# A change to a kernel

A Trainium2 kernel in raw Bass. Each change is traced through the code before it is run; then its result is given, and at the end why.

## The inputs

From the reference program:

~~~python
kernel_name = 'mk_hybrid_d1_jaxref_r8_40dc5c'
~~~

The reference program's inputs, by name, type and shape:

~~~text
L0_attn_a_x: float32 [2, 1024, 128]
L0_attn_a_W: float32 [384, 128]
L0_attn_a_b: float32 [384]
L0_attn_b_norm_w: float32 [128]
L0_attn_b_w_q: float32 [128, 1024]
L0_attn_b_w_k: float32 [128, 1024]
L0_attn_b_w_v: float32 [128, 1024]
L0_attn_b_w_out: float32 [1024, 128]
L0_attn_b_scorer_w: float32 [128, 1]
L0_attn_b_scorer_b: float32 [1]
L0_ffn_weight_q: int8 [128, 128]
L0_ffn_weight_scale: float32 [128]
L0_ffn_bias: float32 [128]
~~~

## The kernel

This version passes the check below. Parts that the changes do not touch are left out, as marked.

~~~python
from contextlib import ExitStack
import concourse.bass as bass
from concourse import mybir
F32 = mybir.dt.float32
BF16 = mybir.dt.bfloat16
I32 = mybir.dt.int32
U32 = mybir.dt.uint32
ALU = mybir.AluOpType
ACT = mybir.ActivationFunctionType
X = mybir.AxisListType.X
P = 128
BATCH, SEQ, DIM = 2, 1024, 128
TILES = SEQ // P
NT = BATCH * TILES
BANK = 512
HEADS_A, HD_A = 16, 8
QUAD = 4
GROUPS = HEADS_A // QUAD
PARTS = 3
ROWS = PARTS * PARTS * HD_A
MROWS = ROWS + PARTS
BIG = -1.0e30
MAGIC = 1.5 * 2.0 ** 23
HEADS_B, HD_B = 16, 64
PAIRS = HEADS_B // 2
PICKED = 32
KEYS = P + PICKED
MAX_UNITS = []
for _t in range(TILES):
    _n = QUAD if _t < 2 else (2 if _t < 4 else 1)
    MAX_UNITS += [(_t, h, _n) for h in range(0, QUAD, _n)]
MAX_SLOTS = len(MAX_UNITS) + 1
PROB_GROUPS = []
for _c in range(SEQ // BANK):
    for _j in range(4 * (_c + 1)):
        _lo = max(BANK * _c, P * _j)
        _w = BANK * (_c + 1) - _lo
        PROB_GROUPS.append((_c, _j, _lo, _w, max(1, min(QUAD, BANK // _w))))
PROB_UNITS = []
for _g, (_c, _j, _lo, _w, _n) in enumerate(PROB_GROUPS):
    PROB_UNITS += [(_g, h, _n) for h in range(0, QUAD, _n)]
NG, NU = len(PROB_GROUPS), len(PROB_UNITS)
DIAG = [_j * P >= BANK * _c for _c, _j, *_ in PROB_GROUPS]
UNITS_OF = [[u for u, x in enumerate(PROB_UNITS) if x[0] == g] for g in range(NG)]
MASKED = [u for u, x in enumerate(PROB_UNITS) if DIAG[x[0]]]
def order_of_step():
    cols = [(PROB_GROUPS[g][3]) * n for g, _, n in PROB_UNITS]
    total, at, items, done = sum(cols), 0, [], []
    for u, c in enumerate(cols):
        items.append((at / total + SCORE_LAG, 0, "score", u))
        at += c
        done.append(at / total)
    for g in range(NG):
        items.append((done[UNITS_OF[g][-1]] + SCORE_LAG + WEIGH_LAG, 1, "weigh", g))
    at = 0
    for k in range(MAX_SLOTS):
        items.append((MAX_SHARE * at / total + (TURN_LAG if k == len(MAX_UNITS) else 0), 2, "max", k))
        at += P * (MAX_UNITS[k][0] + 1) * MAX_UNITS[k][2] if k < len(MAX_UNITS) else 0
    return [(what, n) for _, _, what, n in sorted(items)]
SCORE_LAG = 0.04
WEIGH_LAG = 0.05
TURN_LAG = 0.08
MAX_SHARE = 0.82
STEP = order_of_step()
PROB_SLOTS = NU // 2
SCORE_BANKS = 3
def last_in_bank(u):
    bank = u % SCORE_BANKS
    if u >= SCORE_BANKS:
        return u - SCORE_BANKS
    return max(v for v in range(2 * NU) if v % SCORE_BANKS == bank) - 2 * NU
def make_identity(pool, tile, made):
    pool.memset(tile[:], 0.0).then_inc(made, 1)
    pool.wait_ge(made, 1)
    pool.affine_select(out=tile[:], in_=tile[:], compare_op=ALU.not_equal, fill=1.0, base=0,
                       pattern=[[-1, P]], channel_multiplier=1).then_inc(made, 1)
def over(ap, shape):
    return ap.to_broadcast(shape)
class Chain:
    def __init__(self, engine, sem):
        self.engine, self.sem, self.done = engine, sem, 0
    def __call__(self, instruction):
        instruction.then_inc(self.sem, 1)
        self.done += 1
        self.engine.wait_ge(self.sem, self.done)
def build(nc, x, w, b, norm_w, w_q, w_k, w_v, w_out, scorer_w, scorer_b, ffn_w, ffn_s, ffn_b, out):
# ... lines 87 to 93 stand in the diff
            return whole.enter_context(nc.sbuf_tensor(name, shape, dt))
        PS = whole.enter_context(nc.psum_tensor("PS", [P, 8, BANK], F32))
        xs = keep("xs", [P, BATCH, TILES, DIM], F32)
# ... lines 97 to 109 stand in the diff
        def sem(name):
            return ctx.enter_context(nc.semaphore(name))
        wsb = sb("wsb", [P, 3, P], F32)
        wT = sb("wT", [P, 3, P], F32)
# ... lines 114 to 127 stand in the diff
        dve_chain = sem("dve_chain")
        centred, squared, varied, rooted, normed = (sem(n) for n in ("centred", "squared", "varied", "rooted", "normed"))
        wT_ready, wT_copied, hT_ready, hT_copied = (sem(n) for n in ("wT_ready", "wT_copied", "hT_ready", "hT_copied"))
        q_ready, q_taken, k_ready, k_taken, v_ready, v_taken = (
            sem(n) for n in ("q_ready", "q_taken", "k_ready", "k_taken", "v_ready", "v_taken"))
# ... lines 133 to 139 stand in the diff
            for i in range(BATCH):
                sp.dma_start(xs[:, i], xv[:, i]).then_inc(x_in[i], 16)
            sp.dma_start(wsb[:], w.rearrange("(r p) c -> p r c", p=P)).then_inc(w_in, 16)
            for r in range(2):
                sp.dma_start(bcol[:, r:r + 1], b[P * r:P * (r + 1)].rearrange("(h d) -> d h", d=HD_A)[:, :, None],
                             allow_slow_non_contiguous=True).then_inc(w_in, 16)
            sp.dma_start(bvrow[:], over(b[2 * P:3 * P][None], [P, P])).then_inc(w_in, 16)
# ... lines 147 to 163 stand in the diff
            make_identity(pool, identb, idb_made)
            pool.memset(causal[:], 0.0).then_inc(causal_made, 1)
            pool.wait_ge(causal_made, 1)
            pool.affine_select(out=causal[:], in_=causal[:], compare_op=ALU.is_ge, fill=BIG, base=0,
                               pattern=[[-1, P]], channel_multiplier=1).then_inc(causal_made, 1)
# ... lines 169 to 186 stand in the diff
                    dve.wait_ge(q_ready, 2 * i + k + 1)
                    dve.tensor_scalar(qk[:, 0, i, BANK * k:BANK * (k + 1)], PS[:, 5, :], bcol[:, 0:1],
                                      float(HD_A) ** -0.5, ALU.add, ALU.mult).then_inc(q_taken, 1)
                dve.wait_ge(hi_made[0], 2 * i + 1)
                dve.tensor_tensor(rest[:, 0, i], qk[:, 0, i], parts[:, 0, 0, i], ALU.subtract).then_inc(rest_made[0], 1)
                if i == 0:
                    dve.wait_ge(va_made, 2)
                    dve.wait_ge(w_in, 64)
                for t in range(TILES):
                    if t % 4 == 0:
                        dve.wait_ge(v_ready, 2 * i + t // 4 + 1)
                    dve.tensor_tensor(va[:, i, :, t, :, 0:HD_A],
                                      PS[:, 7, P * (t % 4):P * (t % 4 + 1)].rearrange("p (g h d) -> p g h d", g=GROUPS, h=QUAD),
                                      bvrow[:].rearrange("p (g h d) -> p g h d", g=GROUPS, h=QUAD), ALU.add).then_inc(v_taken, 1)
                dve.wait_ge(rest_made[0], i + 1)
                dve.wait_ge(hi_made[0], 2 * i + 2)
                dve.tensor_tensor(parts[:, 0, 2, i], rest[:, 0, i], parts[:, 0, 1, i], ALU.subtract).then_inc(lo_made[0], 1)
        @block.scalar
        def _(act):
            act.wait_ge(wT_ready, 1)
            for r in range(2):
                act.activation(wT[:, r].rearrange("p (d h) -> p d h", d=HD_A),
                               PS[:, 0, P * r:P * (r + 1)].rearrange("p (h d) -> p d h", d=HD_A), ACT.Copy).then_inc(wT_copied, 1)
# ... lines 210 to 216 stand in the diff
                    act.activation(hT[:, i, BANK * k:BANK * (k + 1)], PS[:, 1 + 2 * i + k, :], ACT.Copy).then_inc(hT_copied, 1)
            for i in range(BATCH):
                for k in range(2):
                    act.wait_ge(k_ready, 2 * i + k + 1)
                    act.activation(qk[:, 1, i, BANK * k:BANK * (k + 1)], PS[:, 6, :], ACT.Identity,
                                   bias=bcol[:, 1:2]).then_inc(k_taken, 1)
                for side, taken in ((1, k_taken), (0, q_taken)):
                    act.wait_ge(taken, 2 * (i + 1))
                    act.activation(parts[:, side, 0, i], qk[:, side, i], ACT.Copy).then_inc(hi_made[side], 1)
                for side in (1, 0):
                    act.wait_ge(rest_made[side], i + 1)
                    act.activation(parts[:, side, 1, i], rest[:, side, i], ACT.Copy).then_inc(hi_made[side], 1)
        @block.tensor
        def _(pe):
            pe.wait_ge(w_in, 64)
            pe.wait_ge(id_made, 2)
            for r in range(3):
                mm = pe.transpose(PS[:, 0, P * r:P * (r + 1)], wsb[:, r], ident[:])
            mm.then_inc(wT_ready, 1)
            for i in range(BATCH):
                pe.wait_ge(normed, i + 1)
                for t in range(TILES):
                    mm = pe.transpose(PS[:, 1 + 2 * i + t // 4, P * (t % 4):P * (t % 4 + 1)], xn[:, i, t], ident[:])
                    if t % 4 == 3:
                        mm.then_inc(hT_ready, 1)
            pe.wait_ge(wT_copied, 3)
            for i in range(BATCH):
                for k in range(2):
                    n = 2 * i + k
                    pe.wait_ge(hT_copied, n + 1)
                    pe.wait_ge(q_taken, n)
                    pe.matmul(PS[:, 5, :], wT[:, 0], hT[:, i, BANK * k:BANK * (k + 1)], start=True, stop=True).then_inc(q_ready, 1)
                    pe.wait_ge(k_taken, n)
                    pe.matmul(PS[:, 6, :], wT[:, 1], hT[:, i, BANK * k:BANK * (k + 1)], start=True, stop=True).then_inc(k_ready, 1)
                    pe.wait_ge(v_taken, 4 * n)
                    for t in range(4):
                        mm = pe.matmul(PS[:, 7, P * t:P * (t + 1)], hT[:, i, BANK * k + P * t:BANK * k + P * (t + 1)], wT[:, 2],
                                       start=True, stop=True)
                    mm.then_inc(v_ready, 1)
def layer_norm(dve, chain, src, xc, sq, dst, st, i, centred, squared, varied, rooted, normed):
    chain(dve.tensor_reduce(st[0], src, X, ALU.add))
    chain(dve.tensor_scalar(st[1], st[0], 1.0 / DIM, None, ALU.mult))
    dve.tensor_tensor(xc, src, over(st[1][:, :, None], [P, TILES, DIM]), ALU.subtract).then_inc(centred, 1)
    dve.wait_ge(squared, i + 1)
    chain(dve.tensor_reduce(st[3], sq, X, ALU.add))
    dve.tensor_scalar(st[2], st[3], 1.0 / DIM, 1e-5, ALU.mult, ALU.add).then_inc(varied, 1)
    dve.wait_ge(rooted, i + 1)
    chain(dve.reciprocal(st[0], st[2]))
    dve.tensor_tensor(dst, xc, over(st[0][:, :, None], [P, TILES, DIM]), ALU.mult).then_inc(normed, 1)
def layer_norm_act(act, xc, sq, var, i, centred, squared, varied, rooted):
    act.wait_ge(centred, i + 1)
# ... lines 268 to 283 stand in the diff
        neg = sb("neg", [P, 2, QUAD, TILES], F32)
# ... lines 285 to 291 stand in the diff
        max_scored, max_drained, neg_chain = sem("max_scored"), sem("max_drained"), sem("neg_chain")
        parts_ready = sem("parts_ready")
        scored, exped, masked, summed = sem("scored"), sem("exped"), sem("masked"), sem("summed")
        o_copied = sem("o_copied")
        sp_met, pool_met = sem("sp_met"), sem("pool_met")
        o_out = [sem(f"o_out{i}") for i in range(2)]
        block = ctx.enter_context(nc.Block())
        CREDIT = SCORE_BANKS
        MCREDIT = 2
        START = 1
        LOADS = (PARTS + 1) * 16
        q_rows = q_dram.rearrange("c (d h) b t -> (c d) h b t", h=HEADS_A)
        k_rows = k_dram.rearrange("a c (d h) b t -> (a c d) h b t", h=HEADS_A)
        def load_stacks(eng, i, par, qbuf, kbuf, done):
            for a in range(PARTS):
                n = PARTS * HD_A
# ... lines 308 to 325 stand in the diff
                for h in range(QUAD):
                    n = PARTS * TILES
                    sp.dma_start(q2[ROWS:MROWS, par, h], nT[n * h:n * (h + 1), par]).then_inc(rows_loaded[par], 16)
            load_rows(0, 0)
            def step(i, par, more_max, more_prob):
                q = i * 2 + par
                if more_max:
                    sp.wait_ge(max_scored, q * MAX_SLOTS + MAX_SLOTS)
                    sp.sem_inc(sp_met, 1)
                    load_stacks(sp, i + 1, par, q1, k1, max_loaded[par])
                if more_prob:
                    sp.wait_ge(summed, q * NG + START)
                    sp.sem_inc(sp_met, 1)
                    load_stacks(sp, i + par, 1 - par, q2, k2, prob_loaded[1 - par])
                    load_v(sp, i + par, 1 - par)
                for c in range(2):
                    if c == 1 and more_prob:
                        load_rows(i + par, 1 - par)
                    sp.wait_ge(o_copied, q * 2 + c + 1 + START)
                    sp.sem_inc(sp_met, 1)
                    sp.dma_start(o_dram[par, bass.ds(i, 1), :, BANK * c:BANK * (c + 1)].rearrange("g p n -> p (g n)"),
                                 ob[:, c]).then_inc(o_out[c], 16)
            with sp.Fori(0, GROUPS - 1) as i:
                step(i, 0, True, True)
                step(i, 1, True, True)
            step(GROUPS - 1, 0, False, True)
            step(GROUPS - 1, 1, False, False)
            for c in range(2):
# ... lines 354 to 362 stand in the diff
                    g, h0, nh = PROB_UNITS[u]
                    w = PROB_GROUPS[g][3]
                    s = (NU * par + u) % PROB_SLOTS
                    pool.wait_ge(exped, i * (2 * NU) + NU * par + u + 1 + CREDIT)
                    pool.sem_inc(pool_met, 1)
                    v = probs[:, s, 0:nh * w].rearrange("p (h w) -> p h w", h=nh)[:, :, 0:P]
                    pool.affine_select(out=v, in_=v, compare_op=ALU.is_ge, fill=zero, base=0,
                                       pattern=[[0, nh], [1, P]], channel_multiplier=-1).then_inc(masked, 1)
            with pool.Fori(0, GROUPS - 1) as i:
                step(i, 0)
                step(i, 1)
            step(GROUPS - 1, 0)
            step(GROUPS - 1, 1)
        @block.vector
        def _(dve):
            dve.sem_inc(max_drained, MCREDIT)
            def maxima(i, par):
                q = i * 2 + par
                for k, (t, h0, nh) in enumerate(MAX_UNITS):
                    s = (MAX_SLOTS * par + k) % 2
                    w = P * (t + 1)
                    if w <= BANK:
                        per = min(nh, BANK // w) if t < 2 else 1
                        src = PS[:, 2 * s:2 * s + nh // per, 0:per * w]
                        src = src.rearrange("p b (h w) -> p (b h) w", w=w) if nh // per == 1 or per * w == BANK else src
                    else:
                        src = PS[:, 2 * s:2 * s + 2, :].rearrange("p b n -> p (b n)")[:, 0:w][:, None]
                    dve.wait_ge(max_scored, q * MAX_SLOTS + k + 1)
                    dve.tensor_reduce(neg[:, par, h0:h0 + nh, t], src, X, ALU.max, negate=True).then_inc(max_drained, 1)
                dve.wait_ge(max_drained, q * MAX_SLOTS + MAX_SLOTS - 1 + MCREDIT)
                np_ = nparts[:, par]
                dve.tensor_copy(np_[:, :, 0], neg[:, par]).then_inc(neg_chain, 1)
                dve.wait_ge(neg_chain, q * 4 + 1)
                dve.tensor_tensor(nrest[:, par], neg[:, par], np_[:, :, 0], ALU.subtract).then_inc(neg_chain, 1)
                dve.wait_ge(neg_chain, q * 4 + 2)
                dve.tensor_copy(np_[:, :, 1], nrest[:, par]).then_inc(neg_chain, 1)
                dve.wait_ge(neg_chain, q * 4 + 3)
                dve.tensor_tensor(np_[:, :, 2], nrest[:, par], np_[:, :, 1], ALU.subtract).then_inc(neg_chain, 1)
                s = (MAX_SLOTS * par + MAX_SLOTS - 1) % 2
                dve.wait_ge(max_scored, q * MAX_SLOTS + MAX_SLOTS)
                dve.wait_ge(rows_loaded[par], i * 64 + 16 * START)
                dve.tensor_copy(nT[:, par], PS[0:96, 2 * s, 0:P // 2].bitcast(BF16)).then_inc(parts_ready, 1)
                dve.wait_ge(parts_ready, q + 1)
                dve.sem_inc(max_drained, 1)
            maxima(0, 0)
            with dve.Fori(0, GROUPS - 1) as i:
                maxima(i, 1)
                maxima(i + 1, 0)
            maxima(GROUPS - 1, 1)
        @block.scalar
        def _(act):
            act.sem_inc(exped, CREDIT)
            act.sem_inc(o_copied, START)
            def step(i, par):
                q = i * 2 + par
                for u, (g, h0, nh) in enumerate(PROB_UNITS):
                    w = PROB_GROUPS[g][3]
                    at = NU * par + u
                    if at >= PROB_SLOTS:
                        act.wait_ge(summed, i * (2 * NG) + NG * ((at - PROB_SLOTS) // NU) + PROB_UNITS[(at - PROB_SLOTS) % NU][0] + 1 + START)
                    else:
                        act.wait_ge(summed, i * (2 * NG) + START)
                    act.wait_ge(scored, i * (2 * NU) + at + 1)
                    act.activation(probs[:, at % PROB_SLOTS, 0:nh * w], PS[:, 4 + at % SCORE_BANKS, 0:nh * w],
                                   ACT.Exp).then_inc(exped, 1)
                    if u == UNITS_OF[4][3]:
                        copy_out(i, par, 0)
                copy_out(i, par, 1)
            def copy_out(i, par, c):
                q = i * 2 + par
                act.wait_ge(o_out[c], q * 16 + 16 * START)
                act.wait_ge(summed, q * NG + (4 if c == 0 else NG) + START)
                act.activation(ob[:, c], PS[:, 7, :], ACT.Copy).then_inc(o_copied, 1)
            with act.Fori(0, GROUPS - 1) as i:
                step(i, 0)
                step(i, 1)
            step(GROUPS - 1, 0)
            step(GROUPS - 1, 1)
        @block.tensor
        def _(pe):
            pe.sem_inc(summed, START)
            def maximum(i, par, k):
# ... lines 445 to 449 left out
                if k == MAX_SLOTS - 1:
                    pe.wait_ge(neg_chain, q * 4 + 4)
                    pe.transpose(PS[0:96, 2 * s, 0:P // 2].bitcast(BF16),
                                 nparts[:, par].rearrange("p h c t -> p (h c t)"), identb[:]).then_inc(max_scored, 1)
# ... lines 454 to 456 left out
                for n in range(nh):
# ... lines 458 to 463 left out
                    for bank, at, s0, ws in pieces:
                        last = s0 + ws == w
                        mm = pe.matmul(PS[:, bank, at:at + ws], q1[:, par, h, P * t:P * (t + 1)],
                                       k1[:, par, h, s0:s0 + ws], start=True, stop=not last)
                        if last:
                            mm = pe.matmul(PS[:, bank, at + ws - P:at + ws], identb[:], causal[:], start=False, stop=True)
                mm.then_inc(max_scored, 1)
            def score(i, par, u):
# ... lines 472 to 474 left out
                if u == 0:
                    pe.wait_ge(prob_loaded[par], (i + 1) * (LOADS + 16))
                    pe.wait_ge(rows_loaded[par], (i + 1) * 64 + 16 * START)
                pe.wait_ge(exped, i * (2 * NU) + last_in_bank(at) + 1 + CREDIT)
                for n in range(nh):
                    mm = pe.matmul(PS[:, 4 + at % SCORE_BANKS, n * w:(n + 1) * w], k2[:, par, h0 + n, P * j:P * (j + 1)],
                                   q2[:, par, h0 + n, lo:lo + w], start=True, stop=True)
                mm.then_inc(scored, 1)
            def weigh(i, par, g):
# ... lines 484 to 492 left out
                for h in range(QUAD):
                    u = UNITS_OF[g][h // per]
                    s = (NU * par + u) % PROB_SLOTS
                    mm = pe.matmul(PS[32 * h:32 * (h + 1), 7, lo - BANK * c:BANK], vb[:, par, j, h],
# ... lines 497 to 509 left out
            with pe.Fori(0, GROUPS - 1) as i:
                step(i, 0, True)
                step(i, 1, True)
            step(GROUPS - 1, 0, True)
            step(GROUPS - 1, 1, False)
def gather_a(nc, PS, xs, ident, o_dram):
    with ExitStack() as ctx:
        def sb(name, shape, dt):
            return ctx.enter_context(nc.sbuf_tensor(name, shape, dt))
        def sem(name):
            return ctx.enter_context(nc.semaphore(name))
        oT = sb("oT", [P, BATCH, GROUPS, SEQ], F32)
        y = sb("y", [P, BATCH, TILES, DIM], F32)
# ... lines 523 to 525 left out
        block = ctx.enter_context(nc.Block())
        @block.sync
        def _(sp):
            for i in range(BATCH):
                sp.dma_start(oT[:, i], o_dram[i].rearrange("g p n -> p g n")).then_inc(o_in[i], 16)
        @block.tensor
        def _(pe):
            for i in range(BATCH):
                pe.wait_ge(o_in[i], 16)
                for t in range(TILES):
# ... lines 536 to 538 left out
                    for g in range(GROUPS):
                        mm = pe.transpose(PS[:, n % 8, P * g:P * (g + 1)], oT[:, i, g, P * t:P * (t + 1)], ident[:])
                    mm.then_inc(turned, 1)
        @block.vector
        def _(dve):
            for n in range(NT):
# ... lines 545 to 548 left out
                dve.tensor_tensor(y[:, n // TILES, n % TILES].rearrange("p (h d) -> p h d", d=HD_A), bank[:, :, 0:HD_A],
                                  over(inv[:, n, :, None], [P, HEADS_A, HD_A]), ALU.mult).then_inc(scaled, 1)
        @block.gpsimd
        def _(pool):
            for n in range(NT):
                pool.wait_ge(scaled, n + 1)
                i, t = n // TILES, n % TILES
                pool.tensor_tensor(xs[:, i, t], xs[:, i, t], y[:, i, t], ALU.add).then_inc(added, 1)
def ffn(nc, PS, xs, identb, wq, ws, wb, out):
    with ExitStack() as ctx:
        def sb(name, shape, dt):
            return ctx.enter_context(nc.sbuf_tensor(name + ("_2" if out is not None else "_1"), shape, dt))
        def sem(name):
            return ctx.enter_context(nc.semaphore(name + ("_2" if out is not None else "_1")))
        shape = [P, BATCH, TILES, DIM]
# ... lines 564 to 568 left out
        xc, sq, xn = sb("fxc", shape, F32), sb("fsq", shape, F32), sb("fxn", shape, F32)
        st = sb("fst", [P, 4, BATCH, TILES], F32)
        amax = sb("amax", [P, 4, BATCH, TILES], F32)
        xq = sb("xq", shape, BF16)
        xqT = sb("xqT", [P, BATCH, SEQ], BF16)
        acc = sb("acc", shape, F32)
        w_in = sem("fw_in")
        dve_chain = sem("fdve_chain")
        centred, squared, varied, rooted, normed = (sem(n) for n in ("fcentred", "fsquared", "fvaried", "frooted", "fnormed"))
# ... lines 578 to 581 left out
        block = ctx.enter_context(nc.Block())
        @block.sync
        def _(sp):
            sp.dma_start(w64[:].rearrange("p c w -> p (c w)"), wq.bitcast(I32)).then_inc(w_in, 16)
            sp.dma_start(wsrow[:], over(ws[None], [P, P])).then_inc(w_in, 16)
            sp.dma_start(brow[:], over(wb[None], [P, P])).then_inc(w_in, 16)
            if out is not None:
                for i in range(BATCH):
                    sp.wait_ge(added, i + 1)
                    sp.dma_start(out[:, i], xs[:, i]).then_inc(stored, 16)
                sp.wait_ge(stored, 16 * BATCH)
        @block.vector
        def _(dve):
            chain = Chain(dve, dve_chain)
            for i in range(BATCH):
                layer_norm(dve, chain, xs[:, i], xc[:, i], sq[:, i], xn[:, i], [st[:, k, i] for k in range(4)],
                           i, centred, squared, varied, rooted, normed)
                dve.wait_ge(normed, i + 1)
                chain(dve.tensor_reduce(amax[:, 0, i], xn[:, i], X, ALU.max, apply_absolute_value=True))
                chain(dve.tensor_scalar(amax[:, 2, i], amax[:, 0, i], 1e-6, 1.0 / 127.0, ALU.max, ALU.mult))
                chain(dve.reciprocal(amax[:, 3, i], amax[:, 2, i]))
                dve.tensor_tensor(xc[:, i], xn[:, i], over(amax[:, 3, i, :, None], [P, TILES, DIM]), ALU.mult).then_inc(divided, 1)
                dve.wait_ge(clipped, i + 1)
                dve.tensor_scalar(xq[:, i], xc[:, i], MAGIC, MAGIC, ALU.add, ALU.subtract).then_inc(rounded, 1)
            for i in range(BATCH):
                dve.wait_ge(w_in, 48)
                dve.wait_ge(rescaled, TILES * (i + 1))
                dve.tensor_tensor(xn[:, i], acc[:, i], over(wsrow[:, None], [P, TILES, P]), ALU.mult).then_inc(weighted, 1)
                dve.wait_ge(weighted, i + 1)
                dve.wait_ge(biased, i + 1)
                dve.tensor_tensor(xs[:, i], xs[:, i], xn[:, i], ALU.add).then_inc(added, 1)
        @block.gpsimd
        def _(pool):
            for i in range(BATCH):
                pool.wait_ge(divided, i + 1)
                pool.tensor_scalar(xc[:, i], xc[:, i], 127.0, -128.0, ALU.min, ALU.max).then_inc(clipped, 1)
            for i in range(BATCH):
                pool.wait_ge(w_in, 48)
                pool.tensor_tensor(xs[:, i], xs[:, i], over(brow[:, None], [P, TILES, P]), ALU.add).then_inc(biased, 1)
        @block.scalar
        def _(act):
            act.wait_ge(w_in, 48)
            act.activation(wbf[:], w64[:, :, 0], ACT.Copy).then_inc(w_cast, 1)
            for i in range(BATCH):
                layer_norm_act(act, xc[:, i], sq[:, i], st[:, 2, i], i, centred, squared, varied, rooted)
# ... lines 627 to 638 left out
        def _(pe):
            pe.wait_ge(w_cast, 1)
            pe.transpose(PS[:, 6, 0:P // 2].bitcast(BF16), wbf[:], identb[:]).then_inc(w_turned, 1)
            for i in range(BATCH):
                pe.wait_ge(rounded, i + 1)
                for t in range(TILES):
                    mm = pe.transpose(PS[:, i, P // 2 * t:P // 2 * (t + 1)].bitcast(BF16), xq[:, i, t], identb[:])
# ... lines 646 to 654 left out
def attend_b(nc, PS, xs, ident, identb, causal, norm_w, w_q, w_k, w_v, w_out, scorer_w, scorer_b):
    with ExitStack() as ctx:
        def sb(name, shape, dt):
            return ctx.enter_context(nc.sbuf_tensor(name, shape, dt))
# ... lines 659 to 661 left out
        wo = sb("wo", [P, PAIRS, DIM], F32)
        hT = sb("bhT", [P, BATCH, SEQ], F32)
# ... lines 664 to 666 left out
        pick_b(nc, PS, xs, ident, causal, norm_w, w_q, w_k, w_v, w_out, scorer_w, scorer_b, wq, wk, wv, wo, hT, masks, kT, vg)
        windows_b(nc, PS, xs, ident, identb, wq, wk, wv, wo, hT, masks, kT, vg)
def pick_b(nc, PS, xs, ident, causal, norm_w, w_q, w_k, w_v, w_out, scorer_w, scorer_b, wq, wk, wv, wo, hT, masks, kT, vg):
    with ExitStack() as ctx:
        def sb(name, shape, dt):
            return ctx.enter_context(nc.sbuf_tensor(name, shape, dt))
        def sem(name):
            return ctx.enter_context(nc.semaphore(name))
        shape = [P, BATCH, TILES, DIM]
        xc, sq, xn, hn = sb("bxc", shape, F32), sb("bsq", shape, F32), sb("bxn", shape, F32), sb("bhn", shape, F32)
        st = sb("bst", [P, 4, BATCH, TILES], F32)
# ... lines 678 to 681 left out
        scores = sb("scores", [BATCH, SEQ], F32)
        left = sb("left", [BATCH, 2, SEQ], F32)
# ... lines 684 to 694 left out
        centred, squared, varied, rooted, normed = (sem(n) for n in ("bcentred", "bsquared", "bvaried", "brooted", "bnormed"))
# ... lines 696 to 702 left out
        block = ctx.enter_context(nc.Block())
        @block.sync
        def _(sp):
            sp.dma_start(nw[:], norm_w[:, None], allow_slow_non_contiguous=True).then_inc(s_in, 16)
            sp.dma_start(scb[:], over(scorer_b[None], [BATCH, 1]), allow_slow_non_contiguous=True).then_inc(s_in, 16)
# ... lines 708 to 715 left out
        def _(pool):
# ... lines 717 to 721 left out
            pool.affine_select(out=rows[:], in_=rows[:], compare_op=ALU.not_equal, fill=1.0, base=0,
                               pattern=[[-1, BATCH], [0, P]], channel_multiplier=1).then_inc(consts, 1)
            for i in range(BATCH):
                pool.tensor_copy(masks[:, i, :, 0:P], over(causal[:, None], [P, TILES, P])).then_inc(causal_copied, 1)
            for i in range(BATCH):
                pool.wait_ge(normed, i + 1)
                pool.tensor_tensor(xs[:, i], xs[:, i], xn[:, i], ALU.add).then_inc(summed, 1)
        @block.vector
        def _(dve):
            chain = Chain(dve, dve_chain)
            for i in range(BATCH):
                layer_norm(dve, chain, xs[:, i], xc[:, i], sq[:, i], xn[:, i], [st[:, k, i] for k in range(4)],
                           i, centred, squared, varied, rooted, normed)
                dve.wait_ge(squared2, i + 1)
                chain(dve.tensor_reduce(st2[:, 3, i], sq[:, i], X, ALU.add))
                dve.tensor_scalar(st2[:, 2, i], st2[:, 3, i], 1.0 / DIM, 1e-6, ALU.mult, ALU.add).then_inc(varied2, 1)
                dve.wait_ge(rooted2, i + 1)
                chain(dve.reciprocal(st2[:, 0, i], st2[:, 2, i]))
                dve.tensor_tensor(hn[:, i], xn[:, i], over(st2[:, 0, i, :, None], [P, TILES, DIM]), ALU.mult).then_inc(rmsed, 1)
            dve.wait_ge(s_in, 64)
            dve.wait_ge(scored, 1)
            chain(dve.tensor_scalar(scores[:], PS[0:BATCH, 4:6, :].rearrange("p b n -> p (b n)"), scb[:, 0:1], None, ALU.add))
            src = scores[:]
            for r in range(PICKED // 8):
                chain(dve.max(top[:, 8 * r:8 * r + 8], src))
                chain(dve.max_index(index[:, 8 * r:8 * r + 8], top[:, 8 * r:8 * r + 8], src))
                if r < PICKED // 8 - 1:
                    chain(dve.match_replace(left[:, r % 2], top[:, 8 * r:8 * r + 8], src, -3.0e38))
# ... lines 750 to 755 left out
            for i in range(BATCH):
                at = over(picked[:, i][:, None], [P, TILES, PICKED])
                own = over(token[:, :, None], [P, TILES, PICKED])
                dve.tensor_tensor(onehot[:, i], at, own, ALU.is_equal).then_inc(onehots, 1)
                chain(dve.tensor_tensor(later[:, i], at, own, ALU.is_gt))
# ... lines 761 to 774 left out
        def _(act):
            for i in range(BATCH):
                layer_norm_act(act, xc[:, i], sq[:, i], st[:, 2, i], i, centred, squared, varied, rooted)
                act.wait_ge(normed, i + 1)
                act.activation(sq[:, i], xn[:, i], ACT.Square).then_inc(squared2, 1)
# ... lines 780 to 786 left out
            for i in range(BATCH):
                act.wait_ge(gathered, i + 1)
                act.activation(hg[:, i], over(PS[:, 7, PICKED * i:PICKED * (i + 1)][:, None], [P, 4, PICKED]), ACT.Copy,
                               scale=nw[:, 0:1]).then_inc(hg_copied, 1)
        @block.tensor
        def _(pe):
            for i in range(BATCH):
                pe.wait_ge(rmsed, i + 1)
                for t in range(TILES):
                    mm = pe.transpose(PS[:, 2 * i + t // 4, P * (t % 4):P * (t % 4 + 1)], hn[:, i, t], ident[:])
# ... lines 797 to 827 left out
def windows_b(nc, PS, xs, ident, identb, wq, wk, wv, wo, hT, masks, kT, vg):
    with ExitStack() as ctx:
        def sb(name, shape, dt):
            return ctx.enter_context(nc.sbuf_tensor(name, shape, dt))
        def sem(name):
            return ctx.enter_context(nc.semaphore(name))
# ... lines 834 to 852 left out
        block = ctx.enter_context(nc.Block())
        UNITS = [(0, 6), (6, 6), (12, 4)]
        STEP = ["pg", "p0", "s0", "p1", "w0", "s1", "p2", "w1", "p3", "s2", "w2", "w3",
                "q0", "q1", "o0", "k0", "k1", "o1", "v0", "v1", "out"]
        PROJECTIONS = ["q0", "q1", "k0", "k1", "v0", "v1"]
# ... lines 858 to 871 left out
        def _(sp):
            def load(i, par):
                sp.dma_start(hw[:, par], hT[:, par, bass.ds(i * P, P)]).then_inc(h_in[par], 16)
                sp.dma_start(mw[:, par], masks[:, par, bass.ds(i, 1)].rearrange("p o k -> p (o k)")).then_inc(m_in[par], 16)
# ... lines 876 to 890 left out
        def _(dve):
            dve.sem_inc(o_taken, OC)
            def softmax(i, par, u, first=False):
# ... lines 894 to 904 left out
                for b in range(2):
                    ins = dve.tensor_tensor(pr[:, par, h0 + b:h0 + nh:2], full[:, b], over(mx[:, b][:, :, None], [P, per, KEYS]),
                                            ALU.subtract)
                ins.then_inc(s_taken, 1)
            def values(i, par, g):
# ... lines 910 to 916 left out
                dve.tensor_tensor(o[:, 4 * g:4 * g + 4], bank[:, :, 0:HD_B], over(inv[:, par, 4 * g:4 * g + 4, None], [P, 4, HD_B]),
                                  ALU.mult).then_inc(o_taken, 1)
            def output(i, par):
                n = i * 2 + par
                tile = xs[:, par, bass.ds(i, 1)].rearrange("p o c -> p (o c)")
                dve.wait_ge(o_ready, n * NO + NO + OC)
                dve.tensor_tensor(tile, tile, PS[:, 6 + (NO * par + 4) % 2, 0:DIM], ALU.add).then_inc(o_taken, 1)
# ... lines 924 to 939 left out
        def _(act):
# ... lines 941 to 974 left out
            ORDER = ["pg", "p0", "p1", "e0", "p2", "p3", "e1", "q0", "e2", "q1", "o0", "k0", "eg", "k1", "o1", "v0", "v1"]
# ... lines 976 to 983 left out
            for k, name in enumerate(PROJECTIONS):
# ... lines 985 to 987 left out
            for k, name in enumerate(PROJECTIONS):
# ... lines 989 to 997 left out
        def _(pe):
# ... lines 999 to 1013 left out
            def scores(i, par, u, first=False):
# ... lines 1015 to 1028 left out
                for b in range(2):
                    mm = pe.matmul(PS[:, s + b, 0:KEYS * per], identb[:], over(mw[:, par][:, None], [P, per, KEYS]),
                                   start=False, stop=True, skip_group_check=True)
                mm.then_inc(s_ready, 1)
            def turn_probs(i, par, name):
# ... lines 1034 to 1036 left out
                for r in range(4):
# ... lines 1038 to 1041 left out
                    mm = pe.transpose(bank[:, P * r:P * (r + 1)], src, ident[:])
# ... lines 1043 to 1054 left out
            def turn_values(i, par, k):
# ... lines 1056 to 1058 left out
                for r in range(4):
                    e = 2 * (4 * k + r)
                    mm = pe.transpose(bank[:, P * r:P * (r + 1)], o[:, e:e + 2].rearrange("p h d -> p (h d)"), ident[:])
                mm.then_inc(t_ready, 1)
            def output(i, par):
                n = i * 2 + par
                pe.wait_ge(t_taken, t_index(i, par, "o1") + 1)
                bank = PS[:, 6 + (NO * par + 4) % 2, 0:DIM]
# ... lines 1067 to 1090 left out
            for k, name in enumerate(PROJECTIONS):
# ... lines 1092 to 1095 left out
            for k, name in enumerate(PROJECTIONS):
# ... lines 1097 to 1106 left out
def kernel(**inputs):
# ... lines 1108 to 1113 left out
    for name in _INS:
        a = _np.ascontiguousarray(inputs[name])
        if a.dtype.kind in "iu":
            a = a.astype(_np.int64)
        arrays[f"in_{name}_dram"] = a
        args.append(nc.dram_tensor(f"in_{name}_dram", a.shape, _mybir.dt.from_np(a.dtype), kind="ExternalInput").ap())
    args.append(nc.dram_tensor("out_dram", (BATCH, SEQ, DIM), F32, kind="ExternalOutput").ap())
    build(nc, *args)
    return _run(nc, [arrays], core_ids=[0]).results[0]["out_dram"]
~~~

## The check

Each version is built for the chip and then run in the instruction-level simulator with its race detector on. The run must end, and the outputs must be finite and agree with the reference within bounds. A version can fail by a data race, a semaphore race, a deadlock, NaN or inf, wrong values, a read of memory that it has not written, or a refusal by the build. The simulator fills memory that was never written with NaN and refuses most reads of bytes that still belong to an earlier tile.

## Change 1, to the kernel above

~~~diff
--- before.py
+++ after.py
@@ -87,7 +87,6 @@
     xv = x.rearrange("b (t p) c -> p b t c", p=P)
     q_dram = nc.dram_tensor("q_dram", [PARTS, P, BATCH, SEQ], BF16, kind="Internal").ap()
     k_dram = nc.dram_tensor("k_dram", [PARTS, PARTS, P, BATCH, SEQ], BF16, kind="Internal").ap()
-    v_dram = nc.dram_tensor("v_dram", [BATCH, GROUPS, P, TILES * QUAD * 32], F32, kind="Internal").ap()
     o_dram = nc.dram_tensor("o_dram", [BATCH, GROUPS, P, SEQ], F32, kind="Internal").ap()
     with ExitStack() as whole:
         def keep(name, shape, dt):
@@ -97,13 +96,20 @@
         ident = keep("ident", [P, P], F32)
         identb = keep("identb", [P, P], BF16)
         causal = keep("causal", [P, P], BF16)
-        project_a(nc, PS, xs, ident, identb, causal, xv, w, b, q_dram, k_dram, v_dram)
-        attend_a(nc, PS, ident, identb, causal, q_dram, k_dram, v_dram, o_dram)
+        with ExitStack() as ctx:
+            def sb(name, shape, dt):
+                return ctx.enter_context(nc.sbuf_tensor(name, shape, dt))
+            stacks = [sb(name, [P, 2, QUAD, SEQ], BF16) for name in ("q1", "k1", "q2", "k2")]
+            parts = sb("parts", [P, 2, PARTS, BATCH, SEQ], BF16)
+            va = sb("va", [P, BATCH, GROUPS, TILES, QUAD, 32], F32)
+            parts_out = [ctx.enter_context(nc.semaphore(f"parts_out{i}")) for i in range(BATCH)]
+            project_a(nc, PS, xs, ident, identb, causal, xv, w, b, q_dram, k_dram, stacks, parts, va, parts_out)
+            attend_a(nc, PS, ident, identb, causal, q_dram, k_dram, o_dram, stacks, va, parts_out)
         gather_a(nc, PS, xs, ident, o_dram)
         ffn(nc, PS, xs, identb, ffn_w, ffn_s, ffn_b, None)
         attend_b(nc, PS, xs, ident, identb, causal, norm_w, w_q, w_k, w_v, w_out, scorer_w, scorer_b)
         ffn(nc, PS, xs, identb, ffn_w, ffn_s, ffn_b, out.rearrange("b (t p) c -> p b t c", p=P))
-def project_a(nc, PS, xs, ident, identb, causal, xv, w, b, q_dram, k_dram, v_dram):
+def project_a(nc, PS, xs, ident, identb, causal, xv, w, b, q_dram, k_dram, stacks, parts, va, parts_out):
     with ExitStack() as ctx:
         def sb(name, shape, dt):
             return ctx.enter_context(nc.sbuf_tensor(name, shape, dt))
@@ -114,14 +120,11 @@
         bcol = sb("bcol", [P, 2], F32)
         bvrow = sb("bvrow", [P, P], F32)
         xc = sb("xc", [P, BATCH, TILES, DIM], F32)
-        sq = sb("sq", [P, BATCH, TILES, DIM], F32)
         xn = sb("xn", [P, BATCH, TILES, DIM], F32)
         st = sb("st", [P, 4, BATCH, TILES], F32)
         hT = sb("hT", [P, BATCH, SEQ], F32)
         qk = sb("qk", [P, 2, BATCH, SEQ], F32)
         rest = sb("rest", [P, 2, BATCH, SEQ], F32)
-        parts = sb("parts", [P, 2, PARTS, BATCH, SEQ], BF16)
-        va = sb("va", [P, BATCH, GROUPS, TILES, QUAD, 32], F32)
         x_in = [sem(f"x_in{i}") for i in range(BATCH)]
         w_in = sem("w_in")
         id_made, idb_made, causal_made, va_made = sem("id_made"), sem("idb_made"), sem("causal_made"), sem("va_made")
@@ -133,7 +136,7 @@
         hi_made = [sem("q_hi_made"), sem("k_hi_made")]
         rest_made = [sem("q_rest_made"), sem("k_rest_made")]
         lo_made = [sem("q_lo_made"), sem("k_lo_made")]
-        parts_out, v_out = sem("parts_out"), sem("v_out")
+        ones_made = sem("ones_made")
         block = ctx.enter_context(nc.Block())
         @block.sync
         def _(sp):
@@ -147,17 +150,12 @@
             for i in range(BATCH):
                 sp.wait_ge(hi_made[0], 2 * (i + 1))
                 sp.wait_ge(lo_made[0], i + 1)
-                sp.dma_start(q_dram[:, :, i].rearrange("c p t -> p c t"), parts[:, 0, :, i]).then_inc(parts_out, 16)
+                sp.dma_start(q_dram[:, :, i].rearrange("c p t -> p c t"), parts[:, 0, :, i]).then_inc(parts_out[i], 16)
                 sp.wait_ge(hi_made[1], 2 * (i + 1))
                 sp.wait_ge(lo_made[1], i + 1)
                 for a in range(PARTS):
                     sp.dma_start(k_dram[a, :, :, i].rearrange("c p t -> p c t"),
-                                 over(parts[:, 1, a, i][:, None], [P, PARTS, SEQ])).then_inc(parts_out, 16)
-                sp.wait_ge(v_taken, TILES * (i + 1))
-                sp.dma_start(v_dram[i].rearrange("g p n -> p g n"),
-                             va[:, i].rearrange("p g j h d -> p g (j h d)")).then_inc(v_out, 16)
-            sp.wait_ge(parts_out, 16 * 8)
-            sp.wait_ge(v_out, 32)
+                                 over(parts[:, 1, a, i][:, None], [P, PARTS, SEQ])).then_inc(parts_out[i], 16)
         @block.gpsimd
         def _(pool):
             make_identity(pool, ident, id_made)
@@ -169,18 +167,27 @@
             pool.memset(va[:], 0.0).then_inc(va_made, 1)
             pool.wait_ge(va_made, 1)
             pool.memset(va[:, :, :, :, :, HD_A:HD_A + 1], 1.0).then_inc(va_made, 1)
+            pool.wait_ge(va_made, 2)
+            def fill(n):
+                pool.memset(stacks[n][64:P], (0.0, 0.0, 0.0, 1.0)[n]).then_inc(ones_made, 1)
+                pool.wait_ge(ones_made, n + 1)
+            fill(0)
+            fill(1)
             for i in range(BATCH):
                 pool.wait_ge(hi_made[1], 2 * i + 1)
                 pool.tensor_tensor(rest[:, 1, i], qk[:, 1, i], parts[:, 1, 0, i], ALU.subtract).then_inc(rest_made[1], 1)
                 pool.wait_ge(rest_made[1], i + 1)
                 pool.wait_ge(hi_made[1], 2 * i + 2)
                 pool.tensor_tensor(parts[:, 1, 2, i], rest[:, 1, i], parts[:, 1, 1, i], ALU.subtract).then_inc(lo_made[1], 1)
+            pool.wait_ge(lo_made[1], BATCH)
+            fill(2)
+            fill(3)
         @block.vector
         def _(dve):
             chain = Chain(dve, dve_chain)
             for i in range(BATCH):
                 dve.wait_ge(x_in[i], 16)
-                layer_norm(dve, chain, xs[:, i], xc[:, i], sq[:, i], xn[:, i], [st[:, k, i] for k in range(4)],
+                layer_norm(dve, chain, xs[:, i], xc[:, i], xn[:, i], xn[:, i], [st[:, k, i] for k in range(4)],
                            i, centred, squared, varied, rooted, normed)
             for i in range(BATCH):
                 for k in range(2):
@@ -210,7 +217,7 @@
             act.activation(wT[:, 2], PS[:, 0, 2 * P:3 * P], ACT.Copy).then_inc(wT_copied, 1)
             act.wait_ge(w_in, 64)
             for i in range(BATCH):
-                layer_norm_act(act, xc[:, i], sq[:, i], st[:, 2, i], i, centred, squared, varied, rooted)
+                layer_norm_act(act, xc[:, i], xn[:, i], st[:, 2, i], i, centred, squared, varied, rooted)
             for i in range(BATCH):
                 for k in range(2):
                     act.wait_ge(hT_ready, 2 * i + k + 1)
@@ -268,16 +275,13 @@
     act.activation(sq, xc, ACT.Square).then_inc(squared, 1)
     act.wait_ge(varied, i + 1)
     act.activation(var, var, ACT.Sqrt).then_inc(rooted, 1)
-def attend_a(nc, PS, ident, identb, causal, q_dram, k_dram, v_dram, o_dram):
+def attend_a(nc, PS, ident, identb, causal, q_dram, k_dram, o_dram, stacks, va, parts_out):
     with ExitStack() as ctx:
         def sb(name, shape, dt):
             return ctx.enter_context(nc.sbuf_tensor(name, shape, dt))
         def sem(name):
             return ctx.enter_context(nc.semaphore(name))
-        q1 = sb("q1", [P, 2, QUAD, SEQ], BF16)
-        k1 = sb("k1", [P, 2, QUAD, SEQ], BF16)
-        q2 = sb("q2", [P, 2, QUAD, SEQ], BF16)
-        k2 = sb("k2", [P, 2, QUAD, SEQ], BF16)
+        q1, k1, q2, k2 = stacks
         vb = sb("vb", [P, 2, TILES, QUAD, 32], F32)
         probs = sb("probs", [P, PROB_SLOTS, BANK], F32)
         ob = sb("ob", [P, 2, BANK], F32)
@@ -285,7 +289,6 @@
         nrest = sb("nrest", [P, 2, QUAD, TILES], F32)
         nparts = sb("nparts", [P, 2, QUAD, PARTS, TILES], BF16)
         nT = sb("nT", [QUAD * PARTS * TILES, 2, P], BF16)
-        ones_made = sem("ones_made")
         max_loaded = [sem(f"max_loaded{i}") for i in range(2)]
         prob_loaded = [sem(f"prob_loaded{i}") for i in range(2)]
         rows_loaded = [sem(f"rows_loaded{i}") for i in range(2)]
@@ -308,18 +311,18 @@
                 eng.dma_start(qbuf[n * a:n * (a + 1), par], q_rows[:, bass.ds(i * QUAD, QUAD), par]).then_inc(done, 16)
             eng.dma_start(kbuf[0:ROWS, par], k_rows[:, bass.ds(i * QUAD, QUAD), par]).then_inc(done, 16)
         def load_v(eng, i, par):
-            eng.dma_start(vb[:, par].rearrange("p j h d -> p (j h d)"), v_dram[par, bass.ds(i, 1)].rearrange("g p n -> p (g n)")).then_inc(
-                prob_loaded[par], 16)
+            eng.dma_start(vb[:, par].rearrange("p j h d -> p (j h d)"),
+                          va[:, par, bass.ds(i, 1)].rearrange("p g j h d -> p (g j h d)")).then_inc(prob_loaded[par], 16)
         @block.sync
         def _(sp):
             for n in range(2):
                 sp.sem_inc(o_out[n], 16 * START)
                 sp.sem_inc(rows_loaded[n], 16 * START)
-            sp.wait_ge(ones_made, 2)
+            sp.wait_ge(parts_out[0], 64)
             load_stacks(sp, 0, 0, q1, k1, max_loaded[0])
-            sp.wait_ge(ones_made, 4)
             load_stacks(sp, 0, 0, q2, k2, prob_loaded[0])
             load_v(sp, 0, 0)
+            sp.wait_ge(parts_out[1], 64)
             load_stacks(sp, 0, 1, q1, k1, max_loaded[1])
             def load_rows(i, par):
                 sp.wait_ge(parts_ready, i * 2 + par + 1)
@@ -354,9 +357,6 @@
                 sp.wait_ge(o_out[c], 16 * 2 * GROUPS + 16 * START)
         @block.gpsimd
         def _(pool):
-            for n, (buf, value) in enumerate(((q1, 0.0), (k1, 0.0), (q2, 0.0), (k2, 1.0))):
-                pool.memset(buf[64:P], value).then_inc(ones_made, 1)
-                pool.wait_ge(ones_made, n + 1)
             zero = pool.to_reg(0.0)
             def step(i, par):
                 for n, u in enumerate(MASKED):
~~~

### Trace

1. Hunks in order.
 - `build`: drops `v_dram`. It hoists `stacks` (q1, k1, q2, k2), `parts`, `va` and `parts_out[0..1]` into a context spanning `project_a` and `attend_a`.
 - `project_a` allocation: drops `sq`, `parts`, `va`.
 - Semaphores: `parts_out, v_out` become `ones_made`.
 - SP stores: they count on `parts_out[i]`. The `v_taken` wait, the v store and both final waits go.
 - Pool: adds a wait on `va_made` and `fill(0..3)` over `stacks[n][64:P]`.
 - DVE and ACT: pass `xn` where `sq` stood.
 - `attend_a`: takes the stacks, loses its own `ones_made`, reads `va` in `load_v`, waits on `parts_out`, and loses the pool memsets.

2. Space, in bytes per partition.
 - Kept: xs 8192, ident 512, identb 256, causal 256, in all 9216.
 - Hoisted: each stack is 2·4·1024·2 = 16384, so four are 65536; parts 2·3·2·1024·2 = 24576; va 2·4·8·4·32·4 = 32768. Sum 122880.
 - `project_a`: wsb 1536, wT 1536, bcol 8, bvrow 512, xc, xn and hT 8192 each, st 256, qk and rest 16384 each. Sum 61192, total 193288.
 - `attend_a`: NU is 11 + 27 = 38, so PROB_SLOTS = 19 and probs is 38912. With vb 8192, ob 4096, neg 256, nrest 256, nparts 384 and nT 512 this is 52608, total 184704.
 The Trainium skill, on SBUF, gives about 208 KiB usable, 212992 bytes. Both phases fit, with roughly 19 KiB to spare in the larger one.

3. Does `xn` as the square buffer lose data? ACT writes `xn[:, i]` after `centred` reaches i+1. DVE waits `squared` ≥ i+1, then runs `chain(dve.tensor_reduce(st[3], sq, X, ALU.add))`, and Chain waits for that reduction to finish. The final product `dst` goes to `xn[:, i]` only after `rooted` and a chained reciprocal, and it reads `xc` and `st[0]`, not the squares. PE transposes `xn[:, i]` after `normed` ≥ i+1. For i=1 ACT squares into `xn[:, 1]` while PE may read `xn[:, 0]`, which is disjoint. The alias holds for both trips.

4. Are the fills ordered and legal? Each is a GpSimd memset on SBUF partitions 64 to 127, values 0, 0, 0, 1, as in the removed loop. `fill(n)` increments `ones_made` and waits n+1, so all four are complete before Pool leaves the block. Fills 0 and 1 stand before the `rest` subtractions, and nothing they need comes from another engine, so they only delay `rest_made[1]`. Fills 2 and 3 stand after `lo_made[1]` ≥ 2, reached by Pool's own increments. No cycle arises.

5. Removed waits: who now orders the fills before the loads? Rows 64 to 71 are written by both the memset and the DMAs of `load_stacks`. SP no longer waits on `ones_made`. The order rests on the end of `project_a`'s Block. The printed passing code already needs that end to order engines: DVE's first-phase buffers are freed and reused by the next phase. Pool's own wait on `ones_made` 4 makes completion explicit before the boundary, so the order does not lean on queue order alone.

6. The same question for `va`. DVE writes the last `va[:, 1, ...]` tiles, and SP formerly waited `v_taken` ≥ 16. Now no printed wait asks more than PE's 4·3 = 12. After these writes DVE waits `rest_made[0]` ≥ 2 and `hi_made[0]` ≥ 4, then issues the last `parts` subtraction with `lo_made[0]`. SP waits that count to 2 before its last q store. The skill says VectorE's queue is strict FIFO, so this count covers the earlier `va` writes too. The Block boundary of step 5 comes after it as well, before SP in `attend_a` issues `load_v`. That boundary is the riskiest inherited assumption. The Block's exit code is not printed.

7. Do the outstanding DMAs of `project_a` meet reused memory? The q and k stores read `parts`, which stays allocated until after `attend_a`. Input DMAs are awaited through `x_in` and `w_in`. Hence freed qk, rest and xn bytes have no pending DMA reader. `parts_out` lives in the outer context too, so late increments land on the right semaphore.

8. `parts_out` counts. Per batch there is one q store and three k stores, 4·16 = 64. `sp.wait_ge(parts_out[0], 64)` therefore demands full completion of all four, which satisfies the skill's warning that intermediate counts tell nothing. Batch 1 has its own semaphore, so it cannot fill batch 0's count. SP loads q1/k1, q2/k2 and v for par 0, each with batch index `par` = 0. It waits `parts_out[1]` ≥ 64 before `load_stacks(sp, 0, 1, q1, k1, ...)`. The prob stacks for par 1 come later in `step(0, 0)` on the same sequencer, after both waits. Batch slices of q_dram and k_dram are disjoint bytes, so batch 1 stores running beside batch 0 loads do not touch them.

9. `load_v` shape and count. `va[:, par, bass.ds(i, 1)]` has dims p, g=1, j=8, h=4, d=32, flattened to 1024 contiguous floats. `vb[:, par]` flattens to 1024. Partition is dim 0 on both sides and dtypes match, so SP can issue it. A dynamic SBUF source on SP already appears as `hT[:, par, bass.ds(i * P, P)]`. The increment stays 16, so `prob_loaded[par]` ≥ (i+1)·(64+16) still matches: 80 at i=0, 160 at i=1, 320 at i=3. `va` itself is never written in `attend_a`, and element 8 of each 32 is the Pool-written 1.0, with zeros beyond, as the old store copied.

10. Names. No printed use of `v_dram`, `v_out` or the old `sq` remains in these functions. PE lines 445 to 449 and 472 to 474 are left out and may not be guessed at. `gather_a` reuses the hoisted space only after PE's `prob_loaded` waits and SP's `parts_out` waits.

11. Weighing: space, counts, shapes, aliasing and fills close. The riskiest new access is the SBUF read of `va` by `load_v`, ordered by the Block boundary, with DVE's later `lo_made[0]` increment awaited by SP before it. The remaining doubt is that boundary's strength. The forecast is a pass.

Verdict before the run: it passes the check (chance of passing: 87 in 100).

### Result

The version passed the check.

## Why change 1 passed

A near version failed with a data race:

~~~text
RaceCondition: Serialization hazard (Pool instruction with Q7 core 4 writing SBUF partitions 64-79 then Pool instruction with Q7 core 0 writing SBUF partitions 64-79): the earlier instruction is Pool instruction #19 and engine Pool is only synchronized with Pool instructions through #18 when the current instruction issues; two Q7 cores both reading, or both writing, the same 16 SBUF partitions at the same time can corrupt data and hang the Pool engine (seen on trn2 hardware). Make the Pool engine wait for the earlier instruction's completion before it issues the current one.
Earlier instruction:
[cut]
~~~

From that version to this one:

~~~diff
--- before.py
+++ after.py
@@ -180,4 +180,5 @@
                 pool.wait_ge(hi_made[1], 2 * i + 2)
                 pool.tensor_tensor(parts[:, 1, 2, i], rest[:, 1, i], parts[:, 1, 1, i], ALU.subtract).then_inc(lo_made[1], 1)
+            pool.wait_ge(lo_made[1], BATCH)
             fill(2)
             fill(3)
~~~

The easiest place to break is GpSimd's change of start partition. The last subtraction into `parts[:, 1, 2, i]` covers all partitions from 0, so Q7 core 4 writes 64–79. `fill(2)` is `pool.memset(stacks[n][64:P], ...)`, which starts at 64, so core 0 writes 64–79.

The near version differs only by lacking `pool.wait_ge(lo_made[1], BATCH)`. Its message reports exactly "Q7 core 4 writing SBUF partitions 64-79 then ... Q7 core 0", with Pool synchronized through #18 but not #19. The cut listing leaves the instructions unnamed, but the one added line makes Pool wait for the `lo_made[1]` subtractions before `fill(2)`, and with it the race is gone; the pair is that subtraction and `fill(2)`. The deciding rule is the message's: Pool must wait for the earlier completion before issuing the later instruction. The GPSIMD skill page agrees that consecutive Pool instructions are no barrier between cores.

`lo_made[1]` gains one per batch, so waiting for `BATCH` = 2 covers both. The other changes of start are closed alike: `pool.wait_ge(va_made, 2)` stands before `fill(0)`, and `fill` waits `ones_made` at n + 1, so `fill(1)` is complete before the next subtraction at start 0. Dropping either wait was not run.

On a chip. No chip run of this version is shown, and a pass in the simulator leaves that open.

The trace in hindsight. The forecast was right, but its reasons missed the main risk. Step 4 read the fills' waits for values, cycles and completion, and said of the last two that they stand "after `lo_made[1]` ≥ 2, reached by Pool's own increments". It never asked which Q7 core writes partitions 64–79 before and after, so the line that holds the pass was seen only as harmless. Step 1's list also omits that wait.

Step 5 rests on the Block's unprinted exit, as step 6 admits; the pass settles that doubt for the simulator only. Recounted and sound: 193288 and 184704 bytes, 38 units, 64 per `parts_out`, and 80 per `prob_loaded` trip.

To carry over. When a GpSimd memset starting at partition 64 is moved among Pool instructions starting at partition 0, map Q7 cores from each operand's start and check that Pool waits for completion at every change of start.
